# A change to a kernel

A Trainium2 kernel in raw Bass. Each change is traced through the code before it is run; then its result is given, and at the end why.

## The inputs

From the reference program:

~~~python
kernel_name = 'mk_xattn_ffn_d1_seqx_r2_80f759'
_drawn_inputs = setup_inputs
def setup_inputs(seed: int=0):
    np.random.seed(seed)
    _w = jnp.asarray
    def _rec_inputs():
        import jax
        import jax.numpy as jnp
        _rk = jax.random.key(seed)
        x = -0.000125 + 0.9999 * jax.random.normal(jax.random.fold_in(_rk, 1), (8, 100, 512), jnp.float32)
        _lenS = 100 - jax.random.randint(jax.random.fold_in(_rk, 7), (8,), 0, max(1, 100 // 4) + 1, jnp.int32)
        _lenS2 = 722 - jax.random.randint(jax.random.fold_in(_rk, 8), (8,), 0, max(1, 722 // 4) + 1, jnp.int32)
        _ctx_1024P = jax.random.normal(jax.random.fold_in(_rk, 11), (8, 16, 512), jnp.float32)
        _ctx_1024c = jax.random.dirichlet(jax.random.fold_in(_rk, 511), 0.3 * jnp.ones((16,), jnp.float32), (8, 722))
        _ctx_1024t = jnp.einsum('bsk,bkd->bsd', _ctx_1024c, _ctx_1024P)
        _ctx_1024t = _ctx_1024t * jax.lax.rsqrt(jnp.mean(jnp.square(_ctx_1024t)) + 1e-12) * 0.953939
        ctx_1024 = -1.78809e-06 + 0.0312453 * (_ctx_1024t + 0.3 * jax.random.normal(jax.random.fold_in(_rk, 611), (8, 722, 512), jnp.float32))
        return (x, ctx_1024)
    x, ctx_1024 = _rec_inputs()
    def _L0_xattn_setup():
        import jax, jax.numpy as jnp
        import numpy as np
        E, T, H, F = (16, 1024, 512, 2048)
        key = jax.random.key(seed)
        kx, k1, k2, k3 = jax.random.split(key, 4)
        s = 1.0 / np.sqrt(H)
        return {'x': jax.random.normal(kx, (E, T, H), dtype=jnp.float32), 'w1': jax.random.normal(k1, (E, F, H), dtype=jnp.float32) * s, 'v1': jax.random.normal(k2, (E, F, H), dtype=jnp.float32) * s, 'w2': jax.random.normal(k3, (E, F, H), dtype=jnp.float32) * s}
    _L0_xattn_all = _L0_xattn_setup()
    _L0_xattn_in = {k: v for k, v in _L0_xattn_all.items() if k in ()}
    del _L0_xattn_all
    def _L0_ffn_setup():
        import jax, jax.numpy as jnp
        import numpy as np
        B, S, D, F, E = (2, 1024, 512, 1024, 16)
        key = jax.random.key(seed)
        k = jax.random.split(key, 4)
        scale1 = float(np.sqrt(2.0 / D))
        scale2 = float(np.sqrt(2.0 / F))
        return {'h': jax.random.normal(k[0], (B, S, D), dtype=jnp.float32), 'router_w': jax.random.normal(k[1], (D, E), dtype=jnp.float32) * (1.0 / np.sqrt(D)), 'w1': jax.random.normal(k[2], (E, D, F), dtype=jnp.float32) * scale1, 'b1': jnp.zeros((E, F), dtype=jnp.float32), 'w2': jax.random.normal(k[3], (E, F, D), dtype=jnp.float32) * scale2, 'b2': jnp.zeros((E, D), dtype=jnp.float32)}
    _L0_ffn_all = _L0_ffn_setup()
    _L0_ffn_in = {k: v for k, v in _L0_ffn_all.items() if k in ('router_w', 'w1', 'b1', 'w2', 'b2')}
    del _L0_ffn_all
    return {'x': x, 'ctx_1024': ctx_1024, 'L0_ffn_router_w': _L0_ffn_in['router_w'], 'L0_ffn_w1': _L0_ffn_in['w1'], 'L0_ffn_b1': _L0_ffn_in['b1'], 'L0_ffn_w2': _L0_ffn_in['w2'], 'L0_ffn_b2': _L0_ffn_in['b2']}
def setup_inputs(seed=0):
    import zlib
    import numpy as np
    out = dict(_drawn_inputs(seed))
    spreads = {'L0_ffn_b1': (0.0, 0.416), 'L0_ffn_b2': (0.0, 0.407)}
    factors = {}
    for name, (base, spread) in spreads.items():
        noise = np.random.default_rng([zlib.crc32(name.encode()), seed]).standard_normal(out[name].shape)
        drawn = base * np.exp(spread * noise) if base else spread * noise
        out[name] = jnp.asarray(drawn.astype(out[name].dtype))
    for name, factor in factors.items():
        out[name] = (out[name] * factor).astype(out[name].dtype)
    return out
~~~

## The kernel

This version passes the check below. Parts that the changes do not touch are left out, as marked.

~~~python
from contextlib import ExitStack
import numpy as np
import concourse.bass as bass
from concourse import mybir
F32 = mybir.dt.float32
I32 = mybir.dt.int32
U32 = mybir.dt.uint32
ALU = mybir.AluOpType
ACT = mybir.ActivationFunctionType
AX = mybir.AxisListType
P = 128
NB, T, D, S = 8, 100, 512, 722
E, F = 16, 1024
TOK = NB * T
KD = D // P
KF = F // P
SC = -(-S // P)
CW = [min(P, S - P * c) for c in range(SC)]
HC = SC // 2
SA = HC * P
REST = CW[-1] // 16 * 16
U = 32
Q = P // U
DQ = D // Q
FQ = F // Q
CAP = TOK + U
PER = CAP // U
SLOTS = 4
HEAD_END = 5
MAXU = SLOTS + E - 1 + -(-(TOK - E + 1) // U)
BY_SP = 14
XW = DQ + 4
ROW = Q * XW
EPS = 1e-5
EARLY = (0, 0, 1, 1, 1, 2, 4, 3)
C_ID, C_NH = 0, P
C_ONE = P + 1
C_TRI = C_ONE + P
C_EM = C_TRI + T
C_PAD = C_EM + E
PADS = E // Q
C_OWN = C_PAD + PADS
C_UPTO = C_OWN + Q
C_LEAST = C_UPTO + E * E
C_MORE = C_LEAST + E
C_J = C_MORE + E
C_LEFT = C_J + 1
C_TOK = C_LEFT + E
C_SEL = C_TOK + NB * Q
C_ALL = C_SEL + P
# ... lines 51 to 61 left out
    head = np.arange(E) < SLOTS
# ... lines 63 to 69 left out
def build(nc, x, ctx_main, ctx_rest, ctxT_a, ctxT_b, router, w1, b1, w2, b2, consts, out):
    rows = nc.dram_tensor("rows", (E * CAP, ROW), F32).ap()
    out_q = out.rearrange("b t (q d) -> (b t q) d", q=Q)
    with ExitStack() as stack:
        def sb(name, shape, dt=F32):
            return stack.enter_context(nc.sbuf_tensor(name, shape, dt))
        def sem(name):
            return stack.enter_context(nc.semaphore(name))
        def sems(name, n):
            return [sem(f"{name}{i}") for i in range(n)]
# ... lines 80 to 84 left out
        area = sb("area", [P, 2 * (SC * D + KD * S)])
# ... lines 86 to 91 left out
        xnT = sb("xnT", [P, KD, T])
        hidT = sb("hidT", [P, SC, T])
        tT = sb("tT", [P, KD, T])
        row = sb("row", [T, 2, ROW])
        bn_x, ag_x, ve_x, rs_x = sb("bn_x", [T, 6]), sb("ag_x", [T, 2]), sb("ve_x", [T, 1]), sb("rs_x", [T, 1])
        bn_t, ag_t, ve_t, rs_t = sb("bn_t", [T, 6]), sb("ag_t", [T, 2]), sb("ve_t", [T, 1]), [
            row[:, i, :].rearrange("p (q d) -> p q d", q=Q)[:, :, DQ + 2] for i in range(2)]
        top_s = sb("top_s", [T, 1])
        top, cand, who, gate = sb("top", [T, 1]), sb("cand", [T, E]), sb("who", [T, 1]), sb("gate", [T, 1])
        hot, hot_sum = sb("hot", [T, E]), sb("hot_sum", [T, E])
        rank_tmp, rank = sb("rank_tmp", [T, E]), sb("rank", [T, 1])
        pos = [sb(f"pos{i}", [T, 1], U32) for i in range(2)]
        short = sb("short", [1, SLOTS])
        need, end_f = sb("need", [MAXU, E]), sb("end_f", [MAXU, E])
        done = sb("done", [MAXU, E])
        n_i, ends, starts = sb("n_i", [MAXU, E], I32), sb("ends", [1, E], I32), sb("starts", [1, E], I32)
        left, room = sb("left", [MAXU, E]), sb("room", [MAXU, E])
        unit_f, eof, colof = sb("unit_f", [MAXU, 2]), sb("eof", [1, MAXU], I32), sb("colof", [1, MAXU], I32)
        n_less = sb("n_less", [1, 2], I32)
        out_at = [sb(f"out_at{i}", [P, 1], U32) for i in range(2)]
        head = sb("head", [P, SLOTS, XW])
        warm = sb("warm", [1, 1])
        pad_of, pad_n = sb("pad_of", [P, PADS, Q])[:, :, :], sb("pad_n", [P, PADS])[:, :]
        nothing, pad_at = sb("nothing", [P, ROW]), sb("pad_at", [P, PADS], U32)
        used = 0
        def part(n):
            nonlocal used
            used += n
            return area[:, used - n:used]
        cur, curT = part(DQ), part(KD * U)
        h_pre, hT = part(KF * U), part(KF * U)
        y_out = part(2 * DQ).rearrange("p (r d) -> p r d", r=2)
        xr = part(MAXU * XW).rearrange("p (r d) -> p r d", r=MAXU)
        prefix = part(E * E)[0:MAXU, :].rearrange("p (e n) -> p e n", e=E)
        assert used <= 2 * (SC * D + KD * S)
        b2s = xs4[:, :, :].rearrange("p a d -> p (a d)").rearrange("p (e d) -> p e d", e=E)
        b2q = area[0:Q, 2 * (SC * D + KD * S) - E * DQ:]
        assert used + E * DQ <= 2 * (SC * D + KD * S) and E * DQ <= KD * S
        ident, neg_half = con[:, C_ID:C_ID + P], con[0:T, C_NH:C_NH + 1]
        ones_f = con[:, C_ONE:C_ONE + P]
        ones, tri = con[0:T, C_ONE:C_ONE + P], con[0:T, C_TRI:C_TRI + T]
# ... lines 133 to 138 left out
        sel = con[0:Q, C_SEL:C_SEL + P]
        bank = [stack.enter_context(nc.psum_tensor(f"bank{i}", [P, 512], F32)) for i in range(8)]
        p_xa, p_xb, p_xn, p_t, p_att, p_lg, p_rk, p_y = bank
        p_h, p_blk, p_b2 = p_xa, p_xn, (p_xb, p_att, p_t, p_xb)
        s_con0, s_zero = sem("s_con0"), sem("s_zero")
        s_ctxT = [sems(f"s_ctxT{i}_", 2) for i in range(2)]
        s_x, s_ctx = sems("s_x_in", 3), sems("s_ctx", 2)
        s_w1, s_w2 = ([sems(f"{n}_{i}_", 2) for i in range(SLOTS)] for n in ("s_w1", "s_w2"))
        s_b2, s_row = sem("s_b2"), sems("s_row", 2)
        s_unit4, s_near, s_mid, s_far, s_rest, s_blank = (
            sem(n) for n in ("s_unit4", "s_near", "s_mid", "s_far", "s_rest", "s_blank"))
        s_x1ps, s_tps, s_lgps = sems("s_x1ps", 2), sem("s_tps"), sem("s_lgps")
        s_xnps, s_att, s_rkps, s_cntps = sem("s_xnps"), sem("s_att"), sem("s_rkps"), sem("s_cntps")
        s_padv, s_pad_at, s_pad, s_nothing = sem("s_padv"), sem("s_pad_at"), sems("s_pad", PADS), sem("s_nothing")
# ... lines 153 to 156 left out
        s_bnt, s_agt, s_vet, s_rst = (sem(n) for n in ("s_bnt", "s_agt", "s_vet", "s_rst"))
        s_rsum, s_rwc, s_tops = sem("s_rsum"), sem("s_rwc"), sem("s_tops")
        s_x2, s_top, s_cand, s_who, s_hot = (sem(n) for n in ("s_x2", "s_top", "s_cand", "s_who", "s_hot"))
        s_mean, s_sum, s_rank, s_pos, s_gate = (
            sem(n) for n in ("s_mean", "s_sum", "s_rank", "s_pos", "s_gate"))
        s_tab, s_plan, s_eofps, s_eof, s_idx = (sem(n) for n in ("s_tab", "s_plan", "s_eofps", "s_eof", "s_idx"))
        s_pre, s_blk = sems("s_pre", SLOTS), sem("s_blk")
        s_conl, s_rw, s_b1 = sem("s_conl"), sem("s_rw"), sem("s_b1")
        s_empty, s_b2ps, s_b2v = sem("s_empty"), sem("s_b2ps"), sem("s_b2v")
# ... lines 166 to 168 left out
        s_done = sems("s_done", 2)
        s_apart_v, s_apart_p, s_apart_t = (sem(f"s_apart_{n}") for n in "vpt")
        block = stack.enter_context(nc.Block())
        def units(eng):
            return eng.value_load(ends[0:1, E - 1:E], min_val=SLOTS + E, max_val=MAXU)
        def load_unit(eng, j, signal):
            at = bass.ds(j, 1) if not isinstance(j, int) else slice(j, j + 1)
            col = eng.value_load(colof[0:1, at], min_val=0, max_val=E * PER - 1)
            eng.dma_start(xr[:, at, :].rearrange("p o d -> p (o d)"),
                          rows[bass.ds(col * U, U), :].rearrange("t (q d) -> q t d", q=Q)).then_inc(signal, 16)
        @block.sync
        def _(sp):
# ... lines 181 to 194 left out
            def load_weights(n):
                for _ in range(n):
                    load_half(*next(early_weights))
# ... lines 198 to 209 left out
            for b in range(NB):
# ... lines 211 to 213 left out
                        load_ctxT(b + 2, part)
                if b == 2:
                    sp.dma_start(b1s[:, :, :], b1).then_inc(s_b1, 16)
                load_weights(EARLY[b])
                if b + 2 < NB:
                    sp.wait_ge(s_att, b + 1)
                    load_ctx(b + 2)
                if b + 3 < NB:
                    sp.wait_ge(s_x2, b + 1)
                    load_x(b + 3)
                if b == NB - 1:
                    sp.wait_ge(s_x1ps[1], NB)
                    sp.dma_start(b2q.rearrange("q (e d) -> q e d", e=E),
                                 b2.rearrange("e (q d) -> q e d", q=Q)).then_inc(s_b2, 16)
            def apart():
                sp.sem_inc(s_apart_s, 1)
            load_weights(4 * SLOTS - sum(EARLY))
            sp.wait_ge(s_att, NB)
            for i in range(2):
                sp.wait_ge(s_row[i], 16 * (NB // 2))
            sp.wait_ge(s_pad[0], 16)
            sp.dma_start(xr[:, SLOTS, :], rows[U:2 * U, :].rearrange("t (q d) -> q t d", q=Q)).then_inc(s_unit4, 16)
            for i in range(1, PADS):
                sp.wait_ge(s_pad[i], 16)
            sp.wait_ge(s_eof, 2)
            with sp.Fori(SLOTS + 1, 8) as j:
                load_unit(sp, j, s_near)
            with sp.Fori(8, BY_SP) as j:
                load_unit(sp, j, s_mid)
            with sp.Fori(1, E // SLOTS) as g:
                for s in range(SLOTS):
                    before = sp.value_load(ends[0:1, bass.ds(SLOTS * g + (s - SLOTS), 1)],
# ... lines 246 to 255 left out
        def _(pe):
# ... lines 257 to 260 left out
            def transpose_x2(b):
                pe.wait_ge(s_x2, b + 1)
                for q in range(Q):
                    last = nc.tensor.transpose(p_t[:, T * q:T * q + T], row[:, b % 2, XW * q:XW * q + DQ],
                                               ident[0:T, 0:T])
                last.then_inc(s_tps, 1)
            def x1_products(b, part):
# ... lines 268 to 349 left out
            def transpose_tokens(j):
                pe.wait_ge(s_next, j + 1)
                pe.sem_inc(s_apart_t, 1)
                nc.tensor.transpose(p_blk[:, 0:P], cur, ident).then_inc(s_blk, 1)
            def spread_b2(i):
                nc.tensor.matmul(p_b2[i][:, :], sel, b2q[:, D * i:D * i + D], start=True, stop=True).then_inc(s_b2ps, 1)
            pe.sem_inc(s_y, 1)
            transpose_tokens(0)
            transpose_x2(NB - 1)
            first_layer(0, 0, 16)
            transpose_tokens(1)
            logits(NB - 1)
            pe.wait_ge(s_b2, 16)
            spread_b2(0)
            ranks(NB - 1)
            nc.tensor.matmul(p_lg[:, 0:E], ones, hot_sum[:, :], start=True, stop=False)
            nc.tensor.matmul(p_lg[:, 0:E], ones, hot[:, :], start=False, stop=True).then_inc(s_cntps, 1)
# ... lines 367 to 374 left out
            last.then_inc(s_eofps, 1)
            transpose_tokens(3)
            second_layer(1, 1, 16)
            spread_b2(1)
            first_layer(3, 3, 16)
            spread_b2(2)
            second_layer(2, 2, 16)
            pe.wait_ge(s_b2v, 1)
            spread_b2(3)
            transpose_tokens(4)
            pe.wait_ge(s_plan, 1)
            with pe.Fori(0, E // SLOTS) as g:
# ... lines 387 to 403 left out
        def _(act):
# ... lines 405 to 416 left out
            act.sem_inc(s_act, 1)
            act.wait_ge(s_nothing, 2)
            act.dma_start(rows.rearrange("(e n) d -> n e d", e=E)[0:U, 0:SLOTS, :],
                          nothing[0:U, :].unsqueeze(1).to_broadcast([U, SLOTS, ROW])).then_inc(s_empty, 16)
            copy_rows(p_xn, xnT, s_xnps, s_xnT, 0)
            for b in range(NB):
                gelu(b, 0)
# ... lines 424 to 432 left out
            def gelu_unit(j):
                act.wait_ge(s_y, j + 1)
                act.wait_ge(s_hb, j + 1)
                nc.scalar.activation(hT, h_pre, ACT.Gelu).then_inc(s_act, 1)
            nc.scalar.activation(warm[:, :], con[0:1, 0:1], ACT.Gelu)
            for j in range(3):
                gelu_unit(j)
            act.wait_ge(s_eof, 2)
            for i in range(2):
                act.wait_ge(s_row[i], 16 * (NB // 2))
            for i in range(PADS):
                act.wait_ge(s_pad[i], 16)
            act.wait_ge(s_blank, 1)
            for j in range(BY_SP, BY_SP + 2):
                load_unit(act, j, s_far)
            n = units(act)
            rest = act.value_load(n_less[0:1, 1:2], min_val=SLOTS + E - BY_SP - 3, max_val=MAXU - BY_SP - 3)
            threes = act.snap(rest // 3)
            with act.Fori(0, threes) as i:
                gelu_unit(i + 3)
                for k in range(3):
                    load_unit(act, 3 * i + (BY_SP + 2 + k), s_rest)
            with act.Fori(3 * threes + (BY_SP + 2), n) as j:
                load_unit(act, j, s_rest)
            with act.Fori(threes + 3, n) as j:
                gelu_unit(j)
        @block.vector
        def _(dve):
            def apart():
                dve.sem_inc(s_apart_v, 1)
# ... lines 463 to 479 left out
                nc.vector.tensor_tensor(h, h, (p_xa, p_xb)[part][:, 0:HC * T], ALU.mult).then_inc(s_hidT[part], 1)
            def residual(b):
                dve.wait_ge(s_att, b + 1)
                if b > 1:
                    dve.wait_ge(s_row[b % 2], 16 * (b // 2))
                quarters = row[:, b % 2, :].rearrange("p (q d) -> p q d", q=Q)
                xs = quarters[:, :, 0:DQ]
                nc.vector.tensor_tensor(xs, xin[:, b % 3, :].rearrange("p (q d) -> p q d", q=Q),
                                        p_att[0:T, :].rearrange("p (q d) -> p q d", q=Q), ALU.add).then_inc(s_x2, 1)
            def x2_moments(b):
                quarters = row[:, b % 2, :].rearrange("p (q d) -> p q d", q=Q)
                xs = quarters[:, :, 0:DQ]
                dve.wait_ge(s_x2, b + 1)
                moments(b, xs, bn_t, ag_t, ve_t, s_bnt, s_agt, s_vet)
                nc.vector.tensor_copy(quarters[:, :, DQ + 1], ag_t[:, 0:1].to_broadcast([T, Q])).then_inc(s_mean, 1)
            def route(b):
# ... lines 496 to 504 left out
                dve.wait_ge(s_who, b + 1)
                nc.vector.tensor_scalar(hot[:, :], e_low, who[:, 0:1], None, ALU.is_equal).then_inc(s_hot, 1)
                dve.wait_ge(s_rst, b + 1)
                nc.vector.tensor_scalar(top_s[:, :], top[:, :], rs_t[b % 2][:, 0:1], None, ALU.mult).then_inc(s_tops, 1)
            def place(b):
                dve.wait_ge(s_rkps, b + 1)
                nc.vector.tensor_tensor_reduce(rank_tmp[:, :], p_rk[0:T, 0:E], hot[:, :], 1.0, 0.0,
                                               ALU.mult, ALU.add, rank[:, :]).then_inc(s_rank, 1)
                if b + 1 < NB:
                    nc.vector.tensor_tensor(hot_sum[:, :], hot_sum[:, :], hot[:, :], ALU.add).then_inc(s_sum, 1)
                dve.wait_ge(s_tanh, b + 1)
                gates = row[:, b % 2, :].rearrange("p (q d) -> p q d", q=Q)[:, :, DQ]
                nc.vector.tensor_scalar(gates, gate[:, 0:1].to_broadcast([T, Q]), 0.5, 0.5, ALU.mult, ALU.add
                                        ).then_inc(s_gate, 1)
                dve.wait_ge(s_rank, b + 1)
                nc.vector.tensor_scalar(pos[b % 2][:, :], rank[:, :], who[:, 0:1], float(E * CAP), ALU.add, ALU.add
                                        ).then_inc(s_pos, 1)
            def end_head():
                dve.wait_ge(s_headps, 1)
# ... lines 524 to 578 left out
            def plan():
                nc.vector.tensor_scalar(ends[:, :], end_f[0:1, :], float(SLOTS), None, ALU.add)
                nc.vector.scalar_tensor_tensor(out=starts[:, :], in0=end_f[0:1, :], scalar=float(SLOTS), in1=n_i[0:1, :],
                                               op0=ALU.add, op1=ALU.subtract)
                nc.vector.tensor_scalar(n_less[:, 0:1], end_f[0:1, E - 1:E], float(SLOTS - BY_SP - 2), None, ALU.add)
                nc.vector.tensor_scalar(n_less[:, 1:2], end_f[0:1, E - 1:E], float(SLOTS - BY_SP - 3), None, ALU.add
                                        ).then_inc(s_plan, 1)
            def unit_tables():
                dve.wait_ge(s_eofps, 1)
                nc.vector.tensor_scalar(colof[:, :], p_rk[0:1, 64:64 + MAXU], 0.0, float(E * PER - 1), ALU.max, ALU.min
                                        ).then_inc(s_eof, 1)
                nc.vector.tensor_copy(eof[:, :], p_rk[0:1, 0:MAXU]).then_inc(s_eof, 1)
            def b2_copy(i):
                dve.wait_ge(s_b2ps, i + 1)
                nc.vector.tensor_copy(b2s[:, Q * i:Q * i + Q, :].rearrange("p e d -> p (e d)"), p_b2[i][:, :]
                                      ).then_inc(s_b2v, 1)
            def place_of(j):
                at = slice(j, j + 1) if isinstance(j, int) else bass.ds(j, 1)
                return (head if isinstance(j, int) and j < SLOTS else xr)[:, at, :].rearrange("p o d -> p (o d)")
            def expert_of(j):
                if isinstance(j, int) and j < SLOTS:
                    return slice(j, j + 1)
                at = slice(j, j + 1) if isinstance(j, int) else bass.ds(j, 1)
                return bass.ds(dve.value_load(eof[0:1, at], min_val=0, max_val=E - 1), 1)
            def next_tokens(j):
                if isinstance(j, int) and j <= SLOTS:
                    dve.wait_ge(s_pre[j] if j < SLOTS else s_unit4, 16)
                if not (isinstance(j, int) and j == 0):
                    apart()
                    dve.wait_ge(s_blk, j)
# ... lines 609 to 612 left out
            def tokens(j):
                dve.wait_ge(s_blk, j + 1)
                nc.vector.tensor_copy(curT, p_blk[:, 0:P]).then_inc(s_cur, 1)
            def hidden_units(j):
                dve.wait_ge(s_act, j + 1)
                dve.wait_ge(s_hp, j + 1)
                nc.vector.transpose(h_pre, p_h[:, 0:FQ]).then_inc(s_hT, 1)
# ... lines 620 to 651 left out
            route(NB - 1)
            place(NB - 1)
            pads()
            b2_copy(0)
            units_of()
            hidden_units(1)
            tokens(2)
# ... lines 659 to 668 left out
            residual_bias(1, expert_of(1))
            finish(1, 1)
            residual_bias(2, expert_of(2))
            b2_copy(1)
            next_tokens(4)
            hidden_units(3)
            dve.wait_ge(s_xnps, NB)
            b2_copy(2)
            tokens(4)
            hidden_bias(3, expert_of(3))
            dve.wait_ge(s_near, 16 * (7 - SLOTS))
            next_tokens(5)
            residual_bias(3, expert_of(3))
            finish(2, 0)
            b2_copy(3)
            dve.wait_ge(s_eof, 2)
            dve.wait_ge(s_b2v, len(p_b2))
            rest = dve.value_load(n_less[0:1, 0:1], min_val=SLOTS + E - BY_SP - 2, max_val=MAXU - BY_SP - 2)
            last = rest + BY_SP
            def unit(j):
                e = expert_of(j)
                hidden_units(j)
                tokens(j + 1)
                hidden_bias(j, e)
                next_tokens(j + 2)
                residual_bias(j, e)
                finish(j - 1, (j + 1) % 2 if isinstance(j, int) else dve.snap((j + 1) % 2))
            for j in range(SLOTS, 6):
                unit(j)
            dve.wait_ge(s_mid, 16 * (BY_SP - 8))
            with dve.Fori(6, BY_SP - 2) as j:
                unit(j)
            dve.wait_ge(s_far, 32)
            with dve.Fori(BY_SP - 2, BY_SP) as j:
                unit(j)
            dve.wait_ge(s_rest, 16 * rest)
            apart()
            with dve.Fori(BY_SP, last) as j:
                unit(j)
            e = expert_of(last)
            hidden_units(last)
            tokens(last + 1)
            hidden_bias(last, e)
            dve.sem_inc(s_next, 1)
            residual_bias(last, e)
            finish(rest + (BY_SP - 1), dve.snap((last + 1) % 2))
            e = expert_of(last + 1)
            hidden_units(last + 1)
            hidden_bias(last + 1, e)
# ... lines 718 to 723 left out
        def _(pool):
            def apart():
                pool.sem_inc(s_apart_p, 1)
            def inverse_root(b, ve, rs, s_ve, s_rs):
                pool.wait_ge(s_ve, b + 1)
                nc.gpsimd.tensor_tensor(rs, ve, neg_half.to_broadcast(list(rs.shape)), ALU.pow).then_inc(s_rs, 1)
            def scatter_rows(b):
                if b > 1:
                    pool.wait_ge(s_row[b % 2], 16 * (b // 2))
                nc.gpsimd.tensor_copy(row[:, b % 2, :].rearrange("p (q d) -> p q d", q=Q)[:, :, DQ + 3].bitcast(U32),
                                      out_rows[:, Q * b:Q * b + Q]).then_inc(s_idx, 1)
                pool.wait_ge(s_idx, b + 1)
                pool.wait_ge(s_x2, b + 1)
                pool.wait_ge(s_mean, b + 1)
                pool.wait_ge(s_gate, b + 1)
                pool.wait_ge(s_pos, b + 1)
                nc.gpsimd.indirect_dma_start(rows, bass.IndirectOffsetOnAxis(ap=pos[b % 2][:, :], axis=0),
                                             row[:, b % 2, :], None, bounds_check=last_row, oob_is_err=False
                                             ).then_inc(s_row[b % 2], 16)
            last_row, last_out = pool.to_reg(E * CAP - 1), pool.to_reg(Q * TOK - 1)
            pool.sem_inc(s_y_free, 2)
            pool.wait_ge(s_con0, 16)
            inverse_root(0, ve_x[:, :], rs_x[:, :], s_vex, s_rsx)
            nc.gpsimd.memset(nothing[:, :], 0.0).then_inc(s_nothing, 1)
            pool.wait_ge(s_nothing, 1)
            nc.gpsimd.memset(nothing[:, :].rearrange("p (q d) -> p q d", q=Q)[:, :, DQ + 3].bitcast(U32), Q * TOK
                             ).then_inc(s_nothing, 1)
            pool.wait_ge(s_conl, 16)
            pool.wait_ge(s_empty, 16)
            for b in range(NB):
                if b + 1 < NB:
                    inverse_root(b + 1, ve_x[:, :], rs_x[:, :], s_vex, s_rsx)
                if b == HEAD_END + 1:
                    for i in range(2):
                        pool.wait_ge(s_row[i], 16 * ((HEAD_END + 1 - i) // 2))
                        apart()
                    for e in range(SLOTS):
                        pool.dma_start(head[:, e, :], rows[CAP * e:CAP * e + U, :].rearrange("t (q d) -> q t d", q=Q)
                                       ).then_inc(s_pre[e], 16)
                if b > 0:
                    scatter_rows(b - 1)
                inverse_root(b, ve_t[:, 0:1].to_broadcast([T, Q]), rs_t[b % 2], s_vet, s_rst)
            scatter_rows(NB - 1)
            pool.wait_ge(s_pad_at, 1)
            for i in range(PADS):
                apart()
                nc.gpsimd.indirect_dma_start(rows, bass.IndirectOffsetOnAxis(ap=pad_at[:, i:i + 1], axis=0),
                                             nothing[:, :], None, bounds_check=last_row, oob_is_err=False
                                             ).then_inc(s_pad[i], 16)
            pool.wait_ge(s_att, NB)
            nc.gpsimd.memset(xr[:, SLOTS + E:, DQ + 3].bitcast(U32), Q * TOK).then_inc(s_blank, 1)
            def scatter_unit(j, r, before):
                at = slice(j, j + 1) if isinstance(j, int) else bass.ds(j, 1)
                mine = head if isinstance(j, int) and j < SLOTS else xr
# ... lines 778 to 787 left out
                nc.gpsimd.indirect_dma_start(out_q, bass.IndirectOffsetOnAxis(ap=out_at[r][:, :], axis=0),
                                             y_out[:, r, :], None, bounds_check=last_out, oob_is_err=False
                                             ).then_inc(s_done[r], 16)
            for j in range(SLOTS):
                scatter_unit(j, j % 2, 16 * (j // 2) if j > 1 else None)
            pool.wait_ge(s_plan, 1)
            pairs = pool.snap((units(pool) + 1) // 2)
            with pool.Fori(SLOTS // 2, pairs) as i:
                for r in range(2):
                    scatter_unit(2 * i + r, r, 16 * i)
            for r in range(2):
                pool.wait_ge(s_done[r], 16 * pairs)
                apart()
def kernel(x, ctx_1024, L0_ffn_router_w, L0_ffn_w1, L0_ffn_b1, L0_ffn_w2, L0_ffn_b2):
    import concourse.bacc as bacc
# ... lines 803 to 821 left out
    args = [nc.dram_tensor(f"in_{n}", a.shape, mybir.dt.from_np(a.dtype), kind="ExternalInput").ap()
            for n, a in arrays.items()]
    out = nc.dram_tensor("out", (NB, T, D), F32, kind="ExternalOutput").ap()
# ... lines 825 to 828 left out
~~~

## The check

Each version is built for the chip and then run in the instruction-level simulator with its race detector on. The run must end, and the outputs must be finite and agree with the reference within bounds. A version can fail by a data race, a semaphore race, a deadlock, NaN or inf, wrong values, a read of memory that it has not written, or a refusal by the build. The simulator fills memory that was never written with NaN and refuses most reads of bytes that still belong to an earlier tile.

## Change 1, to the kernel above

~~~diff
--- before.py
+++ after.py
@@ -28,11 +28,13 @@
 SLOTS = 4
 HEAD_END = 5
 MAXU = SLOTS + E - 1 + -(-(TOK - E + 1) // U)
-BY_SP = 14
+OWN = 8
+NEAR = 12
+RB = 3
 XW = DQ + 4
 ROW = Q * XW
 EPS = 1e-5
-EARLY = (0, 0, 1, 1, 1, 2, 4, 3)
+EARLY = (0, 0, 1, 1, 1, 2, 4, 7)
 C_ID, C_NH = 0, P
 C_ONE = P + 1
 C_TRI = C_ONE + P
@@ -92,27 +94,28 @@
         xnT = sb("xnT", [P, KD, T])
         hidT = sb("hidT", [P, SC, T])
         tT = sb("tT", [P, KD, T])
-        row = sb("row", [T, 2, ROW])
+        row = sb("row", [T, RB, ROW])
         bn_x, ag_x, ve_x, rs_x = sb("bn_x", [T, 6]), sb("ag_x", [T, 2]), sb("ve_x", [T, 1]), sb("rs_x", [T, 1])
         bn_t, ag_t, ve_t, rs_t = sb("bn_t", [T, 6]), sb("ag_t", [T, 2]), sb("ve_t", [T, 1]), [
-            row[:, i, :].rearrange("p (q d) -> p q d", q=Q)[:, :, DQ + 2] for i in range(2)]
+            row[:, i, :].rearrange("p (q d) -> p q d", q=Q)[:, :, DQ + 2] for i in range(RB)]
         top_s = sb("top_s", [T, 1])
         top, cand, who, gate = sb("top", [T, 1]), sb("cand", [T, E]), sb("who", [T, 1]), sb("gate", [T, 1])
         hot, hot_sum = sb("hot", [T, E]), sb("hot_sum", [T, E])
         rank_tmp, rank = sb("rank_tmp", [T, E]), sb("rank", [T, 1])
-        pos = [sb(f"pos{i}", [T, 1], U32) for i in range(2)]
+        pos = [sb(f"pos{i}", [T, 1], U32) for i in range(RB)]
         short = sb("short", [1, SLOTS])
         need, end_f = sb("need", [MAXU, E]), sb("end_f", [MAXU, E])
         done = sb("done", [MAXU, E])
         n_i, ends, starts = sb("n_i", [MAXU, E], I32), sb("ends", [1, E], I32), sb("starts", [1, E], I32)
         left, room = sb("left", [MAXU, E]), sb("room", [MAXU, E])
         unit_f, eof, colof = sb("unit_f", [MAXU, 2]), sb("eof", [1, MAXU], I32), sb("colof", [1, MAXU], I32)
-        n_less = sb("n_less", [1, 2], I32)
+        n_less = sb("n_less", [1, 1], I32)
         out_at = [sb(f"out_at{i}", [P, 1], U32) for i in range(2)]
         head = sb("head", [P, SLOTS, XW])
+        no_rows = head[:, :, :].rearrange("p r d -> p (r d)")
         warm = sb("warm", [1, 1])
         pad_of, pad_n = sb("pad_of", [P, PADS, Q])[:, :, :], sb("pad_n", [P, PADS])[:, :]
-        nothing, pad_at = sb("nothing", [P, ROW]), sb("pad_at", [P, PADS], U32)
+        pad_at = sb("pad_at", [P, PADS], U32)
         used = 0
         def part(n):
             nonlocal used
@@ -122,11 +125,11 @@
         h_pre, hT = part(KF * U), part(KF * U)
         y_out = part(2 * DQ).rearrange("p (r d) -> p r d", r=2)
         xr = part(MAXU * XW).rearrange("p (r d) -> p r d", r=MAXU)
+        nothing = part(ROW)
         prefix = part(E * E)[0:MAXU, :].rearrange("p (e n) -> p e n", e=E)
         assert used <= 2 * (SC * D + KD * S)
         b2s = xs4[:, :, :].rearrange("p a d -> p (a d)").rearrange("p (e d) -> p e d", e=E)
-        b2q = area[0:Q, 2 * (SC * D + KD * S) - E * DQ:]
-        assert used + E * DQ <= 2 * (SC * D + KD * S) and E * DQ <= KD * S
+        b2q = sb("b2q", [Q, SLOTS, DQ])
         ident, neg_half = con[:, C_ID:C_ID + P], con[0:T, C_NH:C_NH + 1]
         ones_f = con[:, C_ONE:C_ONE + P]
         ones, tri = con[0:T, C_ONE:C_ONE + P], con[0:T, C_TRI:C_TRI + T]
@@ -139,14 +142,13 @@
         sel = con[0:Q, C_SEL:C_SEL + P]
         bank = [stack.enter_context(nc.psum_tensor(f"bank{i}", [P, 512], F32)) for i in range(8)]
         p_xa, p_xb, p_xn, p_t, p_att, p_lg, p_rk, p_y = bank
-        p_h, p_blk, p_b2 = p_xa, p_xn, (p_xb, p_att, p_t, p_xb)
+        p_h, p_blk = p_xa, p_xn
         s_con0, s_zero = sem("s_con0"), sem("s_zero")
         s_ctxT = [sems(f"s_ctxT{i}_", 2) for i in range(2)]
         s_x, s_ctx = sems("s_x_in", 3), sems("s_ctx", 2)
         s_w1, s_w2 = ([sems(f"{n}_{i}_", 2) for i in range(SLOTS)] for n in ("s_w1", "s_w2"))
-        s_b2, s_row = sem("s_b2"), sems("s_row", 2)
-        s_unit4, s_near, s_mid, s_far, s_rest, s_blank = (
-            sem(n) for n in ("s_unit4", "s_near", "s_mid", "s_far", "s_rest", "s_blank"))
+        s_b2, s_b2_rest, s_row = sem("s_b2"), sem("s_b2_rest"), sems("s_row", RB)
+        s_own, s_ld, s_land, s_blank = sems("s_own", OWN - SLOTS), sem("s_ld"), sem("s_land"), sem("s_blank")
         s_x1ps, s_tps, s_lgps = sems("s_x1ps", 2), sem("s_tps"), sem("s_lgps")
         s_xnps, s_att, s_rkps, s_cntps = sem("s_xnps"), sem("s_att"), sem("s_rkps"), sem("s_cntps")
         s_padv, s_pad_at, s_pad, s_nothing = sem("s_padv"), sem("s_pad_at"), sems("s_pad", PADS), sem("s_nothing")
@@ -214,6 +216,7 @@
                         load_ctxT(b + 2, part)
                 if b == 2:
                     sp.dma_start(b1s[:, :, :], b1).then_inc(s_b1, 16)
+                    sp.dma_start(b2q[:, :, :], b2[0:SLOTS].rearrange("e (q d) -> q e d", q=Q)).then_inc(s_b2, 16)
                 load_weights(EARLY[b])
                 if b + 2 < NB:
                     sp.wait_ge(s_att, b + 1)
@@ -221,25 +224,18 @@
                 if b + 3 < NB:
                     sp.wait_ge(s_x2, b + 1)
                     load_x(b + 3)
-                if b == NB - 1:
-                    sp.wait_ge(s_x1ps[1], NB)
-                    sp.dma_start(b2q.rearrange("q (e d) -> q e d", e=E),
-                                 b2.rearrange("e (q d) -> q e d", q=Q)).then_inc(s_b2, 16)
-            def apart():
-                sp.sem_inc(s_apart_s, 1)
-            load_weights(4 * SLOTS - sum(EARLY))
             sp.wait_ge(s_att, NB)
-            for i in range(2):
-                sp.wait_ge(s_row[i], 16 * (NB // 2))
+            for i in range(RB):
+                sp.wait_ge(s_row[i], 16 * len(range(i, NB, RB)))
             sp.wait_ge(s_pad[0], 16)
-            sp.dma_start(xr[:, SLOTS, :], rows[U:2 * U, :].rearrange("t (q d) -> q t d", q=Q)).then_inc(s_unit4, 16)
-            for i in range(1, PADS):
-                sp.wait_ge(s_pad[i], 16)
-            sp.wait_ge(s_eof, 2)
-            with sp.Fori(SLOTS + 1, 8) as j:
-                load_unit(sp, j, s_near)
-            with sp.Fori(8, BY_SP) as j:
-                load_unit(sp, j, s_mid)
+            sp.dma_start(xr[:, SLOTS, :], rows[U:2 * U, :].rearrange("t (q d) -> q t d", q=Q)).then_inc(s_own[0], 16)
+            sp.wait_ge(s_x2, NB)
+            sp.wait_ge(s_xnps, NB)
+            for q in range(Q):
+                sp.dma_start(b2s[U * q:U * q + U, SLOTS:, :],
+                             b2[SLOTS:, DQ * q:DQ * q + DQ].unsqueeze(0).to_broadcast([U, E - SLOTS, DQ])
+                             ).then_inc(s_b2_rest, 16)
+            sp.wait_ge(s_plan, 1)
             with sp.Fori(1, E // SLOTS) as g:
                 for s in range(SLOTS):
                     before = sp.value_load(ends[0:1, bass.ds(SLOTS * g + (s - SLOTS), 1)],
@@ -261,7 +257,7 @@
             def transpose_x2(b):
                 pe.wait_ge(s_x2, b + 1)
                 for q in range(Q):
-                    last = nc.tensor.transpose(p_t[:, T * q:T * q + T], row[:, b % 2, XW * q:XW * q + DQ],
+                    last = nc.tensor.transpose(p_t[:, T * q:T * q + T], row[:, b % RB, XW * q:XW * q + DQ],
                                                ident[0:T, 0:T])
                 last.then_inc(s_tps, 1)
             def x1_products(b, part):
@@ -351,8 +347,6 @@
                 pe.wait_ge(s_next, j + 1)
                 pe.sem_inc(s_apart_t, 1)
                 nc.tensor.transpose(p_blk[:, 0:P], cur, ident).then_inc(s_blk, 1)
-            def spread_b2(i):
-                nc.tensor.matmul(p_b2[i][:, :], sel, b2q[:, D * i:D * i + D], start=True, stop=True).then_inc(s_b2ps, 1)
             pe.sem_inc(s_y, 1)
             transpose_tokens(0)
             transpose_x2(NB - 1)
@@ -360,7 +354,8 @@
             transpose_tokens(1)
             logits(NB - 1)
             pe.wait_ge(s_b2, 16)
-            spread_b2(0)
+            nc.tensor.matmul(p_xb[:, :], sel, b2q[:, :, :].rearrange("q e d -> q (e d)"), start=True, stop=True
+                             ).then_inc(s_b2ps, 1)
             ranks(NB - 1)
             nc.tensor.matmul(p_lg[:, 0:E], ones, hot_sum[:, :], start=True, stop=False)
             nc.tensor.matmul(p_lg[:, 0:E], ones, hot[:, :], start=False, stop=True).then_inc(s_cntps, 1)
@@ -375,12 +370,8 @@
             last.then_inc(s_eofps, 1)
             transpose_tokens(3)
             second_layer(1, 1, 16)
-            spread_b2(1)
             first_layer(3, 3, 16)
-            spread_b2(2)
             second_layer(2, 2, 16)
-            pe.wait_ge(s_b2v, 1)
-            spread_b2(3)
             transpose_tokens(4)
             pe.wait_ge(s_plan, 1)
             with pe.Fori(0, E // SLOTS) as g:
@@ -417,7 +408,7 @@
             act.sem_inc(s_act, 1)
             act.wait_ge(s_nothing, 2)
             act.dma_start(rows.rearrange("(e n) d -> n e d", e=E)[0:U, 0:SLOTS, :],
-                          nothing[0:U, :].unsqueeze(1).to_broadcast([U, SLOTS, ROW])).then_inc(s_empty, 16)
+                          no_rows[0:U, :].unsqueeze(1).to_broadcast([U, SLOTS, ROW])).then_inc(s_empty, 16)
             copy_rows(p_xn, xnT, s_xnps, s_xnT, 0)
             for b in range(NB):
                 gelu(b, 0)
@@ -437,24 +428,9 @@
             nc.scalar.activation(warm[:, :], con[0:1, 0:1], ACT.Gelu)
             for j in range(3):
                 gelu_unit(j)
-            act.wait_ge(s_eof, 2)
-            for i in range(2):
-                act.wait_ge(s_row[i], 16 * (NB // 2))
-            for i in range(PADS):
-                act.wait_ge(s_pad[i], 16)
-            act.wait_ge(s_blank, 1)
-            for j in range(BY_SP, BY_SP + 2):
-                load_unit(act, j, s_far)
+            act.wait_ge(s_plan, 1)
             n = units(act)
-            rest = act.value_load(n_less[0:1, 1:2], min_val=SLOTS + E - BY_SP - 3, max_val=MAXU - BY_SP - 3)
-            threes = act.snap(rest // 3)
-            with act.Fori(0, threes) as i:
-                gelu_unit(i + 3)
-                for k in range(3):
-                    load_unit(act, 3 * i + (BY_SP + 2 + k), s_rest)
-            with act.Fori(3 * threes + (BY_SP + 2), n) as j:
-                load_unit(act, j, s_rest)
-            with act.Fori(threes + 3, n) as j:
+            with act.Fori(3, n) as j:
                 gelu_unit(j)
         @block.vector
         def _(dve):
@@ -480,14 +456,14 @@
                 nc.vector.tensor_tensor(h, h, (p_xa, p_xb)[part][:, 0:HC * T], ALU.mult).then_inc(s_hidT[part], 1)
             def residual(b):
                 dve.wait_ge(s_att, b + 1)
-                if b > 1:
-                    dve.wait_ge(s_row[b % 2], 16 * (b // 2))
-                quarters = row[:, b % 2, :].rearrange("p (q d) -> p q d", q=Q)
+                if b >= RB:
+                    dve.wait_ge(s_row[b % RB], 16 * (b // RB))
+                quarters = row[:, b % RB, :].rearrange("p (q d) -> p q d", q=Q)
                 xs = quarters[:, :, 0:DQ]
                 nc.vector.tensor_tensor(xs, xin[:, b % 3, :].rearrange("p (q d) -> p q d", q=Q),
                                         p_att[0:T, :].rearrange("p (q d) -> p q d", q=Q), ALU.add).then_inc(s_x2, 1)
             def x2_moments(b):
-                quarters = row[:, b % 2, :].rearrange("p (q d) -> p q d", q=Q)
+                quarters = row[:, b % RB, :].rearrange("p (q d) -> p q d", q=Q)
                 xs = quarters[:, :, 0:DQ]
                 dve.wait_ge(s_x2, b + 1)
                 moments(b, xs, bn_t, ag_t, ve_t, s_bnt, s_agt, s_vet)
@@ -505,7 +481,7 @@
                 dve.wait_ge(s_who, b + 1)
                 nc.vector.tensor_scalar(hot[:, :], e_low, who[:, 0:1], None, ALU.is_equal).then_inc(s_hot, 1)
                 dve.wait_ge(s_rst, b + 1)
-                nc.vector.tensor_scalar(top_s[:, :], top[:, :], rs_t[b % 2][:, 0:1], None, ALU.mult).then_inc(s_tops, 1)
+                nc.vector.tensor_scalar(top_s[:, :], top[:, :], rs_t[b % RB][:, 0:1], None, ALU.mult).then_inc(s_tops, 1)
             def place(b):
                 dve.wait_ge(s_rkps, b + 1)
                 nc.vector.tensor_tensor_reduce(rank_tmp[:, :], p_rk[0:T, 0:E], hot[:, :], 1.0, 0.0,
@@ -513,11 +489,11 @@
                 if b + 1 < NB:
                     nc.vector.tensor_tensor(hot_sum[:, :], hot_sum[:, :], hot[:, :], ALU.add).then_inc(s_sum, 1)
                 dve.wait_ge(s_tanh, b + 1)
-                gates = row[:, b % 2, :].rearrange("p (q d) -> p q d", q=Q)[:, :, DQ]
+                gates = row[:, b % RB, :].rearrange("p (q d) -> p q d", q=Q)[:, :, DQ]
                 nc.vector.tensor_scalar(gates, gate[:, 0:1].to_broadcast([T, Q]), 0.5, 0.5, ALU.mult, ALU.add
                                         ).then_inc(s_gate, 1)
                 dve.wait_ge(s_rank, b + 1)
-                nc.vector.tensor_scalar(pos[b % 2][:, :], rank[:, :], who[:, 0:1], float(E * CAP), ALU.add, ALU.add
+                nc.vector.tensor_scalar(pos[b % RB][:, :], rank[:, :], who[:, 0:1], float(E * CAP), ALU.add, ALU.add
                                         ).then_inc(s_pos, 1)
             def end_head():
                 dve.wait_ge(s_headps, 1)
@@ -580,18 +556,16 @@
                 nc.vector.tensor_scalar(ends[:, :], end_f[0:1, :], float(SLOTS), None, ALU.add)
                 nc.vector.scalar_tensor_tensor(out=starts[:, :], in0=end_f[0:1, :], scalar=float(SLOTS), in1=n_i[0:1, :],
                                                op0=ALU.add, op1=ALU.subtract)
-                nc.vector.tensor_scalar(n_less[:, 0:1], end_f[0:1, E - 1:E], float(SLOTS - BY_SP - 2), None, ALU.add)
-                nc.vector.tensor_scalar(n_less[:, 1:2], end_f[0:1, E - 1:E], float(SLOTS - BY_SP - 3), None, ALU.add
+                nc.vector.tensor_scalar(n_less[:, :], end_f[0:1, E - 1:E], float(SLOTS - NEAR - 1), None, ALU.add
                                         ).then_inc(s_plan, 1)
             def unit_tables():
                 dve.wait_ge(s_eofps, 1)
                 nc.vector.tensor_scalar(colof[:, :], p_rk[0:1, 64:64 + MAXU], 0.0, float(E * PER - 1), ALU.max, ALU.min
                                         ).then_inc(s_eof, 1)
                 nc.vector.tensor_copy(eof[:, :], p_rk[0:1, 0:MAXU]).then_inc(s_eof, 1)
-            def b2_copy(i):
-                dve.wait_ge(s_b2ps, i + 1)
-                nc.vector.tensor_copy(b2s[:, Q * i:Q * i + Q, :].rearrange("p e d -> p (e d)"), p_b2[i][:, :]
-                                      ).then_inc(s_b2v, 1)
+            def b2_copy():
+                dve.wait_ge(s_b2ps, 1)
+                nc.vector.tensor_copy(b2s[:, 0:SLOTS, :].rearrange("p e d -> p (e d)"), p_xb[:, :]).then_inc(s_b2v, 1)
             def place_of(j):
                 at = slice(j, j + 1) if isinstance(j, int) else bass.ds(j, 1)
                 return (head if isinstance(j, int) and j < SLOTS else xr)[:, at, :].rearrange("p o d -> p (o d)")
@@ -601,8 +575,10 @@
                 at = slice(j, j + 1) if isinstance(j, int) else bass.ds(j, 1)
                 return bass.ds(dve.value_load(eof[0:1, at], min_val=0, max_val=E - 1), 1)
             def next_tokens(j):
-                if isinstance(j, int) and j <= SLOTS:
-                    dve.wait_ge(s_pre[j] if j < SLOTS else s_unit4, 16)
+                if isinstance(j, int):
+                    dve.wait_ge(s_pre[j] if j < SLOTS else s_own[j - SLOTS], 16)
+                else:
+                    dve.wait_ge(s_land, j + 1)
                 if not (isinstance(j, int) and j == 0):
                     apart()
                     dve.wait_ge(s_blk, j)
@@ -652,7 +628,7 @@
             route(NB - 1)
             place(NB - 1)
             pads()
-            b2_copy(0)
+            b2_copy()
             units_of()
             hidden_units(1)
             tokens(2)
@@ -669,22 +645,17 @@
             residual_bias(1, expert_of(1))
             finish(1, 1)
             residual_bias(2, expert_of(2))
-            b2_copy(1)
             next_tokens(4)
             hidden_units(3)
-            dve.wait_ge(s_xnps, NB)
-            b2_copy(2)
             tokens(4)
             hidden_bias(3, expert_of(3))
-            dve.wait_ge(s_near, 16 * (7 - SLOTS))
             next_tokens(5)
             residual_bias(3, expert_of(3))
             finish(2, 0)
-            b2_copy(3)
             dve.wait_ge(s_eof, 2)
-            dve.wait_ge(s_b2v, len(p_b2))
-            rest = dve.value_load(n_less[0:1, 0:1], min_val=SLOTS + E - BY_SP - 2, max_val=MAXU - BY_SP - 2)
-            last = rest + BY_SP
+            dve.wait_ge(s_b2_rest, 16 * Q)
+            less = dve.value_load(n_less[0:1, 0:1], min_val=SLOTS + E - NEAR - 1, max_val=MAXU - NEAR - 1)
+            last = less + (NEAR - 1)
             def unit(j):
                 e = expert_of(j)
                 hidden_units(j)
@@ -693,17 +664,9 @@
                 next_tokens(j + 2)
                 residual_bias(j, e)
                 finish(j - 1, (j + 1) % 2 if isinstance(j, int) else dve.snap((j + 1) % 2))
-            for j in range(SLOTS, 6):
+            for j in range(SLOTS, OWN - 2):
                 unit(j)
-            dve.wait_ge(s_mid, 16 * (BY_SP - 8))
-            with dve.Fori(6, BY_SP - 2) as j:
-                unit(j)
-            dve.wait_ge(s_far, 32)
-            with dve.Fori(BY_SP - 2, BY_SP) as j:
-                unit(j)
-            dve.wait_ge(s_rest, 16 * rest)
-            apart()
-            with dve.Fori(BY_SP, last) as j:
+            with dve.Fori(OWN - 2, last) as j:
                 unit(j)
             e = expert_of(last)
             hidden_units(last)
@@ -711,7 +674,7 @@
             hidden_bias(last, e)
             dve.sem_inc(s_next, 1)
             residual_bias(last, e)
-            finish(rest + (BY_SP - 1), dve.snap((last + 1) % 2))
+            finish(less + (NEAR - 2), dve.snap((last + 1) % 2))
             e = expert_of(last + 1)
             hidden_units(last + 1)
             hidden_bias(last + 1, e)
@@ -728,50 +691,54 @@
                 pool.wait_ge(s_ve, b + 1)
                 nc.gpsimd.tensor_tensor(rs, ve, neg_half.to_broadcast(list(rs.shape)), ALU.pow).then_inc(s_rs, 1)
             def scatter_rows(b):
-                if b > 1:
-                    pool.wait_ge(s_row[b % 2], 16 * (b // 2))
-                nc.gpsimd.tensor_copy(row[:, b % 2, :].rearrange("p (q d) -> p q d", q=Q)[:, :, DQ + 3].bitcast(U32),
+                if b >= RB:
+                    pool.wait_ge(s_row[b % RB], 16 * (b // RB))
+                nc.gpsimd.tensor_copy(row[:, b % RB, :].rearrange("p (q d) -> p q d", q=Q)[:, :, DQ + 3].bitcast(U32),
                                       out_rows[:, Q * b:Q * b + Q]).then_inc(s_idx, 1)
                 pool.wait_ge(s_idx, b + 1)
                 pool.wait_ge(s_x2, b + 1)
                 pool.wait_ge(s_mean, b + 1)
                 pool.wait_ge(s_gate, b + 1)
                 pool.wait_ge(s_pos, b + 1)
-                nc.gpsimd.indirect_dma_start(rows, bass.IndirectOffsetOnAxis(ap=pos[b % 2][:, :], axis=0),
-                                             row[:, b % 2, :], None, bounds_check=last_row, oob_is_err=False
-                                             ).then_inc(s_row[b % 2], 16)
+                nc.gpsimd.indirect_dma_start(rows, bass.IndirectOffsetOnAxis(ap=pos[b % RB][:, :], axis=0),
+                                             row[:, b % RB, :], None, bounds_check=last_row, oob_is_err=False
+                                             ).then_inc(s_row[b % RB], 16)
             last_row, last_out = pool.to_reg(E * CAP - 1), pool.to_reg(Q * TOK - 1)
             pool.sem_inc(s_y_free, 2)
+            pool.sem_inc(s_land, OWN)
             pool.wait_ge(s_con0, 16)
             inverse_root(0, ve_x[:, :], rs_x[:, :], s_vex, s_rsx)
-            nc.gpsimd.memset(nothing[:, :], 0.0).then_inc(s_nothing, 1)
-            pool.wait_ge(s_nothing, 1)
-            nc.gpsimd.memset(nothing[:, :].rearrange("p (q d) -> p q d", q=Q)[:, :, DQ + 3].bitcast(U32), Q * TOK
-                             ).then_inc(s_nothing, 1)
+            def blank(dst, done, base):
+                nc.gpsimd.memset(dst, 0.0).then_inc(done, 1)
+                pool.wait_ge(done, base + 1)
+                nc.gpsimd.memset(dst.rearrange("p (q d) -> p q d", q=Q)[:, :, DQ + 3].bitcast(U32), Q * TOK).then_inc(done, 1)
+            blank(no_rows, s_nothing, 0)
             pool.wait_ge(s_conl, 16)
             pool.wait_ge(s_empty, 16)
             for b in range(NB):
                 if b + 1 < NB:
                     inverse_root(b + 1, ve_x[:, :], rs_x[:, :], s_vex, s_rsx)
                 if b == HEAD_END + 1:
-                    for i in range(2):
-                        pool.wait_ge(s_row[i], 16 * ((HEAD_END + 1 - i) // 2))
+                    for i in range(RB):
+                        pool.wait_ge(s_row[i], 16 * len(range(i, HEAD_END, RB)))
                         apart()
                     for e in range(SLOTS):
                         pool.dma_start(head[:, e, :], rows[CAP * e:CAP * e + U, :].rearrange("t (q d) -> q t d", q=Q)
                                        ).then_inc(s_pre[e], 16)
                 if b > 0:
                     scatter_rows(b - 1)
-                inverse_root(b, ve_t[:, 0:1].to_broadcast([T, Q]), rs_t[b % 2], s_vet, s_rst)
+                inverse_root(b, ve_t[:, 0:1].to_broadcast([T, Q]), rs_t[b % RB], s_vet, s_rst)
+            pool.wait_ge(s_att, NB)
+            blank(nothing, s_nothing, 2)
+            nc.gpsimd.memset(xr[:, SLOTS + E:, DQ + 3].bitcast(U32), Q * TOK).then_inc(s_blank, 1)
             scatter_rows(NB - 1)
+            pool.wait_ge(s_nothing, 4)
             pool.wait_ge(s_pad_at, 1)
             for i in range(PADS):
                 apart()
                 nc.gpsimd.indirect_dma_start(rows, bass.IndirectOffsetOnAxis(ap=pad_at[:, i:i + 1], axis=0),
                                              nothing[:, :], None, bounds_check=last_row, oob_is_err=False
                                              ).then_inc(s_pad[i], 16)
-            pool.wait_ge(s_att, NB)
-            nc.gpsimd.memset(xr[:, SLOTS + E:, DQ + 3].bitcast(U32), Q * TOK).then_inc(s_blank, 1)
             def scatter_unit(j, r, before):
                 at = slice(j, j + 1) if isinstance(j, int) else bass.ds(j, 1)
                 mine = head if isinstance(j, int) and j < SLOTS else xr
@@ -788,15 +755,45 @@
                 nc.gpsimd.indirect_dma_start(out_q, bass.IndirectOffsetOnAxis(ap=out_at[r][:, :], axis=0),
                                              y_out[:, r, :], None, bounds_check=last_out, oob_is_err=False
                                              ).then_inc(s_done[r], 16)
-            for j in range(SLOTS):
-                scatter_unit(j, j % 2, 16 * (j // 2) if j > 1 else None)
-            pool.wait_ge(s_plan, 1)
-            pairs = pool.snap((units(pool) + 1) // 2)
-            with pool.Fori(SLOTS // 2, pairs) as i:
+            scatter_unit(0, 0, None)
+            pool.wait_ge(s_blank, 1)
+            for i in range(RB):
+                pool.wait_ge(s_row[i], 16 * len(range(i, NB, RB)))
+                apart()
+            pool.wait_ge(s_pad[0], 16)
+            apart()
+            pool.wait_ge(s_eof, 2)
+            for j in range(SLOTS + 1, OWN):
+                load_unit(pool, j, s_own[j - SLOTS])
+            scatter_unit(1, 1, None)
+            for i in range(1, PADS):
+                pool.wait_ge(s_pad[i], 16)
+                apart()
+            for j in range(2, SLOTS):
+                for k in range(2):
+                    load_unit(pool, OWN + 2 * (j - 2) + k, s_ld)
+                scatter_unit(j, j % 2, 16 * (j // 2))
+                pool.wait_ge(s_ld, 32 * (j - 1))
+                pool.sem_inc(s_land, 2)
+            n = units(pool)
+            less = pool.value_load(n_less[0:1, 0:1], min_val=SLOTS + E - NEAR - 1, max_val=MAXU - NEAR - 1)
+            loading, pairs = pool.snap(less // 4), pool.snap((less + (NEAR - 2)) // 2)
+            with pool.Fori(0, loading) as i:
                 for r in range(2):
-                    scatter_unit(2 * i + r, r, 16 * i)
+                    for k in range(2):
+                        load_unit(pool, 4 * i + (NEAR + 2 * r + k), s_ld)
+                    scatter_unit(2 * i + (SLOTS + r), r, 16 * i + 32)
+                    pool.wait_ge(s_ld, 64 * i + (16 * (NEAR - OWN) + 32 * r + 32))
+                    pool.sem_inc(s_land, 2)
+            with pool.Fori(4 * loading + NEAR, n) as j:
+                load_unit(pool, j, s_ld)
+            pool.wait_ge(s_ld, 16 * less + 16 * (NEAR + 1 - OWN))
+            pool.sem_inc(s_land, 4)
+            with pool.Fori(loading, pairs) as i:
+                for r in range(2):
+                    scatter_unit(2 * i + (SLOTS + r), r, 16 * i + 32)
             for r in range(2):
-                pool.wait_ge(s_done[r], 16 * pairs)
+                pool.wait_ge(s_done[r], 16 * pairs + 32)
                 apart()
 def kernel(x, ctx_1024, L0_ffn_router_w, L0_ffn_w1, L0_ffn_b1, L0_ffn_w2, L0_ffn_b2):
     import concourse.bacc as bacc
~~~

### Trace

1. Hunks in order.
- Constants: `BY_SP` becomes `OWN = 8`, `NEAR = 12`, `RB = 3`; the last `EARLY` entry becomes 7.
- `row`, `rs_t` and `pos` get three slots; `n_less` is [1,1]. `no_rows` aliases `head`. `nothing` moves into `area` ahead of `prefix`, and `b2q` becomes its own [4,4,128] tensor.
- Semaphores: `s_own`, `s_ld`, `s_land` and `s_b2_rest` replace `s_unit4`, `s_near`, `s_mid`, `s_far` and `s_rest`.
- SP: `b2q` is loaded at b=2, four broadcast DMAs fill `b2s[:, 4:]`, and the unit loads 5..13 are gone.
- PE: one b2 matmul into `p_xb`, the other three gone. ACT: its loads are gone and it waits on `s_plan`.
- DVE: row indices mod 3, `less`, one `b2_copy`, and `next_tokens` waits on `s_own` or `s_land`.
- Pool: `blank`, a reordered tail, and all loads from unit 5 on.

2. Weights. `EARLY` sums to 0+0+1+1+1+2+4+7 = 16 = 4*SLOTS, so the removed `load_weights(4 * SLOTS - sum(EARLY))` would load 0. The order of halves is unchanged. The body of load_half is left out.

3. Space. `area` holds 2*(3072+2888) = 11920 words. MAXU = 4+15+25 = 44. Used is 128+128+256+256+256+5808+528+256 = 7616, so the assert holds. Outside it, `row` grows 2112 bytes, the separate `nothing` gives 2112 back, and `b2q` adds 2048. The total cannot be formed, since some allocations are left out; the growth is about 2 KiB.

4. Row slots. Does `residual(3)` overwrite row 0 too early? It waits `s_row[0] >= 16*(3//3)`, which is scatter 0. Batch 7 uses slot 1 and waits 32, scatters 1 and 4. `rs_t`, `pos`, `gates` and the PE transpose all use mod RB. The scatter of b-3 also waited on the gate and position of that batch, which follow its PE transpose, so the PE read is over. At b=6 Pool waits len(range(i,5,3)) = 2,2,1, exactly scatters 0..4. The final totals are 3,3,2 = 8. Every count agrees.

5. `no_rows`. `head` has 4*132 = 528 columns = ROW. Pool raises `s_nothing` to 1, waits, then to 2; ACT waits 2 and reads by DMA with `s_empty`. Pool waits `s_empty` 16 before its DMAs into `head`. Increments 3 and 4 come after that wait, so they cannot satisfy ACT's wait of 2.

6. `nothing` in `area`, words 6832..7360. Can attention data still be live there? `pool.wait_ge(s_att, NB)` precedes the blank, and PE matmuls complete in program order, so earlier products have been read. `s_att` 8 is needed anyway by `inverse_root(7)` through `s_x2`, so the wait adds no cycle. `pool.wait_ge(s_nothing, 4)` precedes the pad DMAs. `prefix` moves to 7360..7616, still in the region that was attention data before; units_of is left out, but its call follows residual(7).

7. b2 for experts 0..3. `b2q` arrives on `s_b2`, PE waits 16, and the matmul is `sel` [4,128] with a [4,512] operand: one bank, 512 fp32. `b2_copy` waits `s_b2ps` 1 and fills 4*128 columns. The old `pe.wait_ge(s_b2v, 1)` protected the second write of `p_xb`, which no longer exists. The dropped DVE wait for `s_b2v` 4 leaves a DVE write read much later by DVE. The Trainium skill (VectorE: DVE Perf Modes) says DRAIN alone does not make such a read safe and that an intervening op removed the staleness. Here `units_of`, several hidden_units and their waits lie between.

8. b2 for experts 4..15. Each DMA writes partitions 32q..32q+31 and columns 4..15 of `b2s` from `b2[4:, 128q:128q+128]`, the same mapping as `sel`. `b2s` aliases `xs4`; do readers remain? Its layout is left out. SP waits `s_x2` 8 (the last DVE read of `xin`) and `s_xnps` 8, the wait the old third copy used. DVE waits `16 * Q` = 64, the full total of four DMAs, before any unit past 3 reads its bias. The columns are disjoint from `b2_copy`. That suspicion has closing waits on both sides.

9. Units 4..7. SP loads 4 on `s_own[0]`, Pool loads 5,6,7 on `s_own[1..3]`; `next_tokens(4..7)` are called with Python ints and match. Pool waits all `s_row`, `s_pad[0]` and `s_eof` 2. Do these units need the other pads? `units` has minimum SLOTS+E = 20, which points to one post-head unit at least per expert, so units 4..7 belong to experts at most 3. `pad_of` is [P, PADS, Q], which suggests pad 0 is experts 0..3; pads is left out, so this rests on shape. Later loads wait all pads.

10. Counts with n units. less = n-13 and last = less+11 = n-2, as before (n-16+14); `finish(less + 10)` is n-3. `s_ld`: j=2 waits 32, j=3 waits 64 (units 8..11). Loop i=0: 96 then 128, matching 12,13 then 14,15; a middle trip i=2, r=1 waits 128+64+32+32 = 256 = 16 units, 8..23. The final wait is 16*(n-13)+80 = 16*(n-8), every load. The skill's DMA page warns that two in-flight DMAs sharing a semaphore can fill a smaller count; each wait here is the full total issued so far.

11. `s_land` starts at 8, then 10, 12, plus 4 per loop trip, plus 4. With less = 4q+r the end is 16+4q = n+3-r, at least n. The last `next_tokens` is n-1 and waits n. When `s_land` is 12+4q, units through 11+4q have landed. For n=20: less 7, loading 1, land 12, 14, 16, then units 16..19, then 20.

12. Is there a cycle? Scatter of unit 2i+4+r needs `finish` of it, called in unit 2i+5+r after `next_tokens(2i+7+r)`, which wants `s_land` 2i+8+r, or `s_own[3]` for i=0, r=0. Pool has already given 12+4i+2r. Scatters 2 and 3 need only `s_own`. Pool's `s_eof` wait sits behind scatter 0 only; the old `s_near` wait already placed unit_tables before `next_tokens(5)`, and finish(1) precedes that point too.

13. Scatter counts. pairs = (n-3)//2 is the ceiling of (n-4)/2; before is 16i+32, two earlier uses. For n=21 the extra unit 21 uses the blanked column, and `s_blank` is waited before loads reach slots 20 and up. Slot 43 is the highest index. The last waits are 16*pairs+32, every scatter.

14. Table readers. Pool reads `ends` and `n_less` after `s_eof` 2, as ACT did before; ACT and SP now wait `s_plan`, the increment on the last plan instruction of a FIFO engine. The removed SP `apart` has no printed caller, nor does `s_apart_s` appear in the printed declaration.

15. Weighing: no fault was found. The riskiest new access is the SP write of `b2s[:, 4:]` over `xs4`, closed by `sp.wait_ge(s_x2, NB)` and `sp.wait_ge(s_xnps, NB)`. Next is the early read of units 5..7 with only pad 0. The forecast is a pass, with remaining risk in left-out lines and space.

Verdict before the run: it passes the check (chance of passing: 80 in 100).

### Result

The version passed the check. It also gave the right result on a Trainium2 chip.

## Why change 1 passed

A near version read memory that it had not written, or went out of bounds:

~~~text
RuntimeError: Attempt to read data for sbuf tensor ends (id: 42) accessed memory that's uninitialized
~~~

From that version to this one:

~~~diff
--- before.py
+++ after.py
@@ -236,4 +236,5 @@
                              b2[SLOTS:, DQ * q:DQ * q + DQ].unsqueeze(0).to_broadcast([U, E - SLOTS, DQ])
                              ).then_inc(s_b2_rest, 16)
+            sp.wait_ge(s_plan, 1)
             with sp.Fori(1, E // SLOTS) as g:
                 for s in range(SLOTS):
~~~

The place most easily broken is SP's read of the unit table. `before = sp.value_load(ends[0:1, ...` stands at the head of SP's last loop, whose remaining lines are left out, and DVE's `plan()` writes `ends`. In the kernel before the change SP reached that loop only after `sp.wait_ge(s_eof, 2)`. The change moves the unit loads to Pool and removes that wait with them.

The SP waits that remain before the loop, on `s_att`, `s_row`, `s_pad[0]`, `s_x2` and `s_xnps`, do not mention the plan. The new `sp.wait_ge(s_plan, 1)` restores the order: `s_plan` is raised by the last instruction of `plan()`, after the write of `ends`, and the Trainium skill describes the VectorE queue as strict FIFO.

The near version differs by that one line, and its run reports a read of `ends` that is uninitialized. The message names no engine; likely it is SP's `value_load`, because only SP's stream differs. The deciding rule comes from the code and the message: a register load of a table that another engine writes must follow a wait that covers the table's writer.

The load counts also hold. Each `s_ld` wait equals 16 times all loads issued so far, ending at 16*(n-8), and the final `s_land` is n+3-r, at least n.

The trace in hindsight. The forecast was right. Step 14 decided it, with "ACT and SP now wait `s_plan`", the line the near version lacks. The last step ranked other accesses as riskier and did not name this read. Step 9 rested on the shape of `pad_of` with pads left out, step 8 on the unseen layout of `xs4`, steps 6 and 7 on the left-out units_of and DVE lines, and step 3 formed no total. The result settles that the build has space and that this input ran without a race report; other unit counts were not run.

To carry over. When a change moves DMA loads from one engine to another and deletes the waits that stood before them, check every `value_load` left on the old engine for a wait that still covers the writer of its table.
